# A change to a kernel

A Trainium2 kernel in raw Bass. Each change is traced through the code before it is run; then its result is given, and at the end why.

## The inputs

From the reference program:

~~~python
kernel_name = 'mk_seq_preln_d1_jaxref_r8_6cd500'
~~~

The reference program's inputs, by name, type and shape:

~~~text
L0_attn_x: float32 [4, 512, 256]
L0_attn_Wq: float32 [256, 256]
L0_attn_Wk: float32 [256, 256]
L0_attn_Wv: float32 [256, 256]
L0_attn_Wo: float32 [256, 256]
L0_attn_lq1: float32 [8]
L0_attn_lk1: float32 [8]
L0_attn_lq2: float32 [8]
L0_attn_lk2: float32 [8]
L0_ffn_router_weight: float32 [16, 256]
L0_ffn_e_bias: float32 [16]
L0_ffn_w_up: float32 [16, 256, 128]
L0_ffn_w_down: float32 [16, 128, 256]
L0_ffn_shared_up: float32 [256, 512]
L0_ffn_shared_down: float32 [512, 256]
~~~

## The kernel

This version passes the check below. Parts that the changes do not touch are left out, as marked.

~~~python
import math
from contextlib import ExitStack
from collections import namedtuple
import concourse.bass as bass
from concourse import mybir
F32 = mybir.dt.float32
F32R = mybir.dt.float32r
BF16 = mybir.dt.bfloat16
ALU = mybir.AluOpType
ACT = mybir.ActivationFunctionType
AX = mybir.AxisListType
P = 128
LAMBDA_INIT = 0.8 - 0.6 * math.exp(-0.3 * 12)
EPS = 1e-5
GROUPS = 4
# ... lines 16 to 23 left out
def allocator(nc, stack, where, block=""):
    def tensor(name, shape, dt=F32):
        where[name] = stack.enter_context(nc.sbuf_tensor(block + name, list(shape), dt))
# ... lines 27 to 33 left out
def chained(eng, semaphore, base=0):
    count = [0]
    def link(ins):
        count[0] += 1
        ins.then_inc(semaphore, 1)
        eng.wait_ge(semaphore, base + count[0])
    link.count = count
    return link
def stand(eng, passed):
    eng.sem_inc(passed, 1)
# ... lines 44 to 47 left out
def entries(buf, first, n):
    return buf[:, bass.ds(first, n), :]
def entry(buf, at):
    return entries(buf, at, 1).rearrange("p a s -> p (a s)")
def store_parts(sp, D, K, S, b):
    for m in range(D.KC):
        n = D.G // D.KC
        steps = slice(b * D.G + m * n, b * D.G + (m + 1) * n)
        for dst, at, low in ((S.q, 4 * b + m, 2), (S.k, 4 * b + D.KC + m, 1)):
            sp.dma_start(dst[steps, :, :, low].rearrange("g s r t -> (g s r) t").bitcast(F32),
                         K.part_l[:, at, :].bitcast(F32)).then_inc(K.parts_stored, 16)
            places = slice(0, 2) if low == 2 else slice(0, 3, 2)
            sp.dma_start(dst[steps, :, :, places].rearrange("g s r c t -> (g s r) c t").bitcast(F32),
                         K.part_h[:, at, :].bitcast(F32).unsqueeze(1).to_broadcast([P, 2, D.T])
                         ).then_inc(K.parts_stored, 16)
    sp.dma_start(S.v[b * D.G:(b + 1) * D.G].rearrange("g p w -> p g w"),
# ... lines 64 to 79 left out
def project(nc, D, K, S):
    B, T, E, TB, KC, G, HD, VD, VW = D.B, D.T, D.E, D.TB, D.KC, D.G, D.HD, D.VD, D.VW
    made = {}
    with ExitStack() as st:
# ... lines 84 to 91 left out
        tensor("std", [P, TB])
        tensor("rstd", [P, TB])
# ... lines 94 to 104 left out
        sems("passed lam_loaded eps_set ident_set ones_set masks_set rings_set w_high w_low table_in dve_step var_ready "
             "std_ready xn_ready xT_turned xTh_ready xTl_ready qk_done v_done ph_ready pl_ready "
             "v_copied lam_dot lam_exped")
        M = named(made)
        LN_STEPS = 2 * TB
# ... lines 110 to 132 left out
        def _(act):
# ... lines 134 to 140 left out
            def spread(b):
                act.wait_ge(M.var_ready, b + 1)
                act.activation(M.std[:, :], M.mv[:, :, 1], ACT.Sqrt, bias=K.eps_col[:, 0:1]
                               ).then_inc(M.std_ready, 1)
# ... lines 145 to 154 left out
            def values(b):
                act.wait_ge(M.v_done, b + 3)
                for t in range(TB):
                    act.copy(K.v_stage[:, bass.ds(b, 1), :, t, :, 0:VD].rearrange("p o g h d -> p (o g) h d"),
                             M.ps_v[t // 2][:, (t % 2) * E:(t % 2 + 1) * E].rearrange(
                                 "p (g h d) -> p g h d", g=G, d=VD)).then_inc(M.v_copied, 1)
# ... lines 161 to 180 left out
        def _(pool):
# ... lines 182 to 189 left out
            pool.affine_select(out=K.ident[:, :], in_=K.ident[:, :], pattern=[[-1, P]],
                               compare_op=ALU.is_equal, fill=0.0, base=0,
# ... lines 192 to 205 left out
            pool.affine_select(out=K.mask_b[:, :, :], in_=K.mask_b[:, :, :], pattern=[[0, 4], [1, P]],
                               compare_op=ALU.is_gt, fill=0.0, base=0,
                               channel_multiplier=-1).then_inc(M.masks_set, 1)
            pool.affine_select(out=K.ident_b[:, :], in_=K.ident_b[:, :], pattern=[[-1, P]],
                               compare_op=ALU.is_equal, fill=0.0, base=0,
# ... lines 211 to 215 left out
        def _(dve):
            def x_tile(b, t):
                return entry(M.x, b * TB + t)
            def norm(b):
                for t in range(TB):
                    if isinstance(b, int) and b == 0:
                        dve.wait_ge(x_loaded[t], 16)
                    dve.bn_stats(M.stats[:, t, :], x_tile(b, t)).then_inc(M.dve_step, 1)
                dve.wait_ge(M.dve_step, LN_STEPS * b + TB)
                stand(dve, M.passed)
                for t in range(TB):
                    dve.bn_aggr(M.mv[:, t, :], M.stats[:, t, :]).then_inc(
                        M.var_ready if t == TB - 1 else M.dve_step, 1)
                dve.wait_ge(M.std_ready, b + 1)
                dve.reciprocal(M.rstd[:, :], M.std[:, :]).then_inc(M.dve_step, 1)
                dve.wait_ge(M.dve_step, LN_STEPS * b + 2 * TB)
                dve.wait_ge(M.xT_turned, b + 1)
                for t in range(TB):
                    dve.tensor_scalar(M.xn[:, t, :], x_tile(b, t), M.mv[:, t, 0:1],
                                      M.rstd[:, t:t + 1], ALU.subtract, ALU.mult).then_inc(M.xn_ready, 1)
            def turned_low(b):
                for c in range(KC):
                    dve.wait_ge(M.xTh_ready, KC * b + c + 1)
                    at = KC * (b % 2) + c
                    dve.tensor_tensor(entry(M.xT_l, at), M.ps_t[c][:, :], entry(M.xT_h, at).bitcast(F32),
                                      ALU.subtract).then_inc(M.xTl_ready, 1)
            def parts_low(b):
                for c in range(4):
                    dve.wait_ge(M.ph_ready, 4 * b + c + 1)
                    dve.scalar_tensor_tensor(entry(K.part_l, 4 * b + c), M.ps_qk[c][:, :],
                                             D.SCALE if c < KC else 1.0,
                                             entry(K.part_h, 4 * b + c).bitcast(F32), ALU.mult,
                                             ALU.subtract).then_inc(M.pl_ready, 1)
            norm(0)
            for b in range(1, B):
                dve.wait_ge(x_loaded[TB - 1 + b], 16)
            turned_low(0)
            with dve.Fori(0, B - 1) as b:
                norm(b + 1)
                parts_low(b)
                turned_low(b + 1)
            parts_low(B - 1)
            link = chained(dve, M.dve_step, LN_STEPS * B)
            dve.wait_ge(M.lam_loaded, 64)
            pairs = M.lam_in[:, :, :].rearrange("p (a two) d -> p a two d", two=2)
            link(dve.tensor_tensor(M.lam_pr[:, :, :], pairs[:, :, 0, :], pairs[:, :, 1, :], ALU.mult))
            dve.tensor_reduce(M.lam_sum[:, :], M.lam_pr[:, :, :], AX.X, ALU.add).then_inc(M.lam_dot, 1)
            dve.wait_ge(M.lam_exped, 1)
            link(dve.tensor_tensor(K.neg_lam[:, :], M.lam_exp[:, 1:2], M.lam_exp[:, 0:1], ALU.subtract))
            link(dve.tensor_scalar(K.neg_lam[:, :], K.neg_lam[:, :], -LAMBDA_INIT, None, ALU.add))
        @block.tensor
        def _(pe):
            pe.wait_ge(M.ident_set, 2)
            def turn(b):
                pe.wait_ge(M.xTl_ready, KC * b + KC)
                for t in range(TB):
                    pe.wait_ge(M.xn_ready, TB * b + t + 1)
                    for c in range(KC):
                        ins = pe.transpose(M.ps_t[c][:, t * P:(t + 1) * P],
                                           M.xn[:, t, c * P:(c + 1) * P], K.ident[:, :])
                ins.then_inc(M.xT_turned, 1)
            def queries_keys(b, j):
                pe.wait_ge(M.xTl_ready, KC * b + 2 * KC)
                pe.wait_ge(M.pl_ready, 4 * b + 4)
                for part in range(4):
                    n, m = part // KC, part % KC
                    if m == 0:
                        pe.wait_ge(M.w_low, n + 1)
                    for c in range(KC):
                        ins = matmul3(pe, M.ps_qk[part][:, :],
                                      [w[:, n, c, m * P:(m + 1) * P] for w in (M.w_h, M.w_l)],
                                      [x[:, KC * j + c, :] for x in (M.xT_h, M.xT_l)],
                                      start=c == 0, stop=c == KC - 1)
                    ins.then_inc(M.qk_done, 1)
            def values(b, j):
                pe.wait_ge(M.w_low, 3)
                pe.wait_ge(M.v_copied, 4 * b + 4)
                for t in range(TB):
                    for c in range(KC):
                        ins = matmul3(pe, M.ps_v[t // 2][:, (t % 2) * E:(t % 2 + 1) * E],
                                      [x[:, KC * j + c, t * P:(t + 1) * P] for x in (M.xT_h, M.xT_l)],
                                      [w[:, 2, c, :] for w in (M.w_h, M.w_l)],
                                      start=c == 0, stop=c == KC - 1)
                ins.then_inc(M.v_done, 1)
            def pair(b, last=False):
                for j in range(2):
                    queries_keys(b + j, j)
                    if not (last and j == 1):
                        turn(b + j + 1)
                    values(b + j, j)
            turn(0)
            with pe.Fori(0, B // 2 - 1) as r:
                pair(2 * r)
            pair(B - 2, last=True)
def mix_tensors(D, tensor):
    H = D.G * 2 * D.TB
    tensor("square", [P, H, D.VD])
    tensor("mean_sq", [P, H])
    tensor("head_std", [P, H])
    tensor("head_rstd", [P, H])
    tensor("normed", [P, D.TB, D.E])
    tensor("stats", [P, D.TB, 6])
    tensor("mv", [P, D.TB, 2])
    tensor("std", [P, D.TB])
    tensor("rstd", [P, D.TB])
def heads_T(K, low, c):
# ... lines 322 to 330 stand in the diff
                   scale=1.0 / D.VD).then_inc(K.head_std_ready, 1)
def heads_high(act, D, K, M, b):
    act.wait_ge(K.heads_turned, b + 1)
    for c in range(D.KC):
        act.copy(heads_T(K, 0, c), M.ps_t[c][:, :]).then_inc(K.aTh_ready, 1)
def spread(act, D, K, M, b):
    act.wait_ge(K.var_ready, b + 1)
    act.activation(M.std[:, :], M.mv[:, :, 1], ACT.Sqrt, bias=K.eps_col[:, 0:1]
                   ).then_inc(K.std_ready, 1)
def rows_high(act, D, K, M, b):
    act.wait_ge(K.rows_turned, b + 2)
# ... lines 342 to 394 stand in the diff
def turn_heads(pe, D, K, M, b):
    pe.wait_ge(K.heads_normed, D.TB * b + D.TB)
    pe.wait_ge(K.y_ready, 2 * b + 2)
    turn(pe, D, K, M, K.heads_turned)
def turn_rows(pe, D, K, M, b):
    pe.wait_ge(K.rows_normed, D.TB * b + D.TB)
    turn(pe, D, K, M, K.rows_turned)
def turn(pe, D, K, M, semaphore):
    for c in range(D.KC):
        for t in range(D.TB):
            ins = pe.transpose(M.ps_t[c][:, t * P:(t + 1) * P],
                               M.normed[:, t, c * P:(c + 1) * P], K.ident[:, :])
    ins.then_inc(semaphore, 1)
def project_heads(pe, D, K, M, b):
    pe.wait_ge(K.aTl_ready, D.KC * b + D.KC)
    pe.wait_ge(K.comb_copied, b + 1)
    for t in range(D.TB):
        for c in range(D.KC):
            ins = matmul3(pe, M.ps_x[t // 2][:, (t % 2) * D.E:(t % 2 + 1) * D.E],
                          [heads_T(K, low, c)[:, t * P:(t + 1) * P] for low in range(2)],
                          [w[:, c, :] for w in (K.wo_h, K.wo_l)],
                          start=c == 0, stop=c == D.KC - 1)
    ins.then_inc(K.projected, 1)
def attend(nc, D, K, S):
    T, TB, VD, VW, SH, ROWS, HD, STEPS = D.T, D.TB, D.VD, D.VW, D.SH, D.ROWS, D.HD, D.STEPS
    RING, E, KC, NS, NX = D.RING, D.E, D.KC, D.NS, D.NX
    ROUNDS = STEPS // RING
    made = {}
    with ExitStack() as st:
        tensor, banks, sems = allocator(nc, st, made, "attend_")
        tensor("weights", [P, 2, 2 * E])
        tensor("m_rows", [2 * SH, 2, T], F32R)
        tensor("probs", [P, 5, 2, 512])
        tensor("pv_copy", [P, T])
        tensor("sums_pv", [P, 2, TB, SH, VW])
        tensor("recip", [P, 2, TB, 2, 2])
        tensor("first", [P, TB, 2, VD])
        tensor("second", [P, TB, 2, VD])
        tensor("neg_max", [P, TB, SH])
        tensor("neg_max2", [P, TB, 2, SH], F32R)
        made["ps_s"] = st.enter_context(nc.psum_tensor("ps_s", [P, 2, 2, 512], F32))
        banks("ps_m", 2)
        made["ps_t"] = made["ps_x"] = made["ps_m"]
        banks("ps_pv", 1)
        banks("ps_turn", 1)
        mix_tensors(D, tensor)
        weights_loaded = [st.enter_context(nc.semaphore(f"weights_loaded{j}")) for j in range(2)]
        m_loaded = [st.enter_context(nc.semaphore(f"m_loaded{j}")) for j in range(RING)]
        sems("passed pv_zeroed s_filled exp_done max_filled max_read max_step max_halves m_turned "
             "m_copied weights_high weights_low cut_done pv_stage pv_copied out_turned acc_stored recip_step recip_ready parts_ready mixed")
        M = named(made)
        def chunk(u):
            if u < 2:
                return [(n, 2 * u + n, 0, 0) for n in range(2)]
            if u < 4:
                return [(n, 2 * (u - 2) + n, kb, col) for n in range(2) for kb, col in ((1, 0), (3, 384))]
            return [(s // 2, s, 2, 256 * (s % 2)) for s in range(SH)]
        CHUNKS = 5
        WEIGHT_ROUNDS = NX // RING
        FILLS = [(3, [s]) for s in range(SH)] + [(2, [s]) for s in range(SH)] + [(1, [0, 1]), (1, [2, 3])] \
            + [(0, list(range(SH)))]
        NF = len(FILLS)
        block = st.enter_context(nc.Block())
        @block.sync
        def _(sp):
            def load_weights(n, j):
                sp.wait_ge(M.weights_low, n + 1)
                up, down = M.weights[:, j % 2, 0:E], M.weights[:, j % 2, E:2 * E]
                if isinstance(n, int):
                    sources = S.shared_up[:, n * P:(n + 1) * P], S.shared_down[n * P:(n + 1) * P, :]
                else:
                    e = bass.ds(n - NS, 1)
# ... lines 467 to 507 left out
        def _(pool):
# ... lines 509 to 511 left out
            pool.sem_inc(K.rows_turned, 1)
            def split_low(n, j):
                at = entry(K.ffn_h, n), entry(K.ffn_l, n)
                pool.wait_ge(M.weights_high, n + 1)
                pool.tensor_tensor(at[1], M.weights[:, j % 2, :], at[0].bitcast(F32), ALU.subtract
                                   ).then_inc(M.weights_low, 1)
            def cut(view):
                pool.affine_select(out=view, in_=view, pattern=[[0, SH], [1, P]], compare_op=ALU.is_ge,
                                   fill=0.0, base=0, channel_multiplier=-1).then_inc(M.cut_done, 1)
            def mix(i, j):
# ... lines 522 to 524 left out
                for n, o in enumerate((M.first, M.second)):
                    pool.tensor_tensor(o[:, :, :, :], pv[:, :, :, n, 0:VD],
                                       M.recip[:, j % 2, :, :, n].unsqueeze(3).to_broadcast([P, TB, 2, VD]),
                                       ALU.mult).then_inc(M.parts_ready, 1)
                pool.wait_ge(M.parts_ready, 2 * i + 2)
                pool.tensor_tensor(entry(K.attn, i), M.first[:, :, :, :].rearrange("p t h d -> p (t h d)"),
                                   M.second[:, :, :, :].rearrange("p t h d -> p (t h d)"), ALU.add
                                   ).then_inc(M.mixed, 1)
            def step(i, j, first=False, weights=True):
                pool.wait_ge(M.exp_done, CHUNKS * i + 2 + 2)
                stand(pool, M.passed)
                cut(M.probs[:, 0:2].rearrange("p u n q -> p (u n) q")[:, :, 0:P])
                pool.wait_ge(M.exp_done, CHUNKS * i + 4 + 2)
                stand(pool, M.passed)
# ... lines 539 to 542 left out
                stand(pool, M.passed)
                halves = M.probs[:, 4].rearrange("p n (a q) -> p (n a) q", a=2)
                cut(halves[:, :, 0:P])
# ... lines 546 to 557 left out
            for j in range(RING):
                step(STEPS - RING + j, j, weights=False)
                if j == 0:
                    square(pool, D, K, M, 0)
# ... lines 562 to 616 left out
        def _(dve):
# ... lines 618 to 620 left out
            def reduce(i, j, f, first=False):
                tile, heads = FILLS[f]
# ... lines 623 to 625 left out
                dve.tensor_reduce(M.neg_max[:, tile, heads[0]:heads[-1] + 1],
                                  M.ps_m[(NF * j + f) % 2][:, 0:len(heads) * (tile + 1) * P]
                                  .rearrange("p (s k) -> p s k", s=len(heads)),
                                  AX.X, ALU.max, negate=True).then_inc(M.max_read, 1)
            def halves(i, first=False):
# ... lines 631 to 638 left out
            def store(i, j):
# ... lines 640 to 647 left out
                dve.reciprocal(r.rearrange("p t h two -> p t (h two)"), M.sums_pv[:, j % 2, :, :, VD]
# ... lines 649 to 651 left out
                dve.tensor_scalar(odd, odd, K.neg_lam[:, 0:1], None, ALU.mult).then_inc(M.recip_ready, 1)
            def step(i, j, first=False, last=False):
                ahead = not (last and j >= RING - 2)
                if last and j == 2:
                    head_scale(dve, D, K, M, 0)
                    norm_heads(dve, D, K, M, 0)
# ... lines 658 to 662 left out
                if ahead:
                    halves(i + 2)
                if last and j == 1:
                    mean_square(dve, D, K, M, 0)
                if last and j == 2:
                    heads_low(dve, D, K, M, 0)
                if last and j == 3:
                    add_rows(dve, D, K, M, 0)
                    row_stats(dve, D, K, M, 0)
                    norm_rows(dve, D, K, M, 0)
            for i in range(2):
                for f in range(NF):
                    reduce(i, i, f, first=i == 0)
                halves(i, first=i == 0)
# ... lines 677 to 684 left out
            rows_low(dve, D, K, M, 0)
        @block.tensor
        def _(pe):
# ... lines 688 to 701 left out
            def maxima(i, j, f):
                tile, heads = FILLS[f]
# ... lines 704 to 706 left out
                for n, s in enumerate(heads):
# ... lines 708 to 710 left out
                diagonal = ps[:, 0:len(heads) * n_k].rearrange("p (s k) -> p s k", s=len(heads))
                pe.matmul(diagonal[:, :, n_k - P:n_k], K.ident_b[:, :], K.mask_b[:, 0:len(heads), :],
# ... lines 713 to 802 left out
def experts(nc, D, K, S):
    B, T, E, TB, KC, G, VD, NE, NX, NS = D.B, D.T, D.E, D.TB, D.KC, D.G, D.VD, D.NE, D.NX, D.NS
    GS = NE // GROUPS
    made = {}
    with ExitStack() as st:
# ... lines 808 to 811 left out
        tensor("logitsT", [NE, T])
        tensor("combT", [NE, T])
        tensor("score", [P, TB, NE])
        tensor("biased", [P, TB, NE])
        tensor("pair_sums", [P, TB * GROUPS, 6])
        tensor("group_score", [P, TB, GROUPS])
        tensor("group_mask", [P, TB, GROUPS])
        tensor("top_val", [P, TB])
        tensor("top_key", [P, TB, NE])
        tensor("first_hot", [P, TB, NE])
        tensor("second_hot", [P, TB, NE])
        tensor("order", [P, NE])
        tensor("comb", [P, TB, NE])
# ... lines 825 to 835 left out
        sems("passed order_set rw_turned rw_high rw_low rw_zeroed "
             "logits_done logits_copied logits_turned scored comb_ready comb_turned comb_stored "
             "up_done relu_done weighted act_done high_done low_done down_done out_copied out_turned y_stored")
        M = named(made)
        def later(what, b, n, last):
            if n < NX:
                what(b, n)
            elif not last:
                what(b + 1, n - NX)
        def activate(eng, b, n):
            k = NX * b + n
            if n < NS:
                eng.wait_ge(M.relu_done, k + 1 + 2)
                eng.wait_ge(M.low_done, k + 1)
                left = M.relu[:, n % 2, :]
            else:
                eng.wait_ge(M.weighted, NE * b + n - NS + 1 + 4)
                left = M.act[:, n % 2, :]
            eng.tensor_tensor(M.act[:, n % 2, :], left, M.relu[:, n % 2, :], ALU.mult
                              ).then_inc(M.act_done, 1)
        def low(eng, b, n):
            k = NX * b + n
            eng.wait_ge(M.high_done, k + 1 + 2)
            eng.wait_ge(M.down_done, k + 1)
            eng.tensor_tensor(M.act_l[:, n % 2, :], M.act[:, n % 2, :], M.act_h[:, n % 2, :].bitcast(F32),
                              ALU.subtract).then_inc(M.low_done, 1)
        block = st.enter_context(nc.Block())
        @block.sync
        def _(sp):
            def store_comb(b):
                sp.wait_ge(K.comb_copied, b + 2)
                sp.dma_start(S.comb[:, bass.ds(b * T, T)], M.combT[:, :]).then_inc(M.comb_stored, 16)
                sp.wait_ge(M.comb_stored, 16 * b + 32)
                stand(sp, M.passed)
            def load_weight(b, e):
                sp.wait_ge(M.weighted, NE * b + e + 1)
                sp.dma_start(M.weight[:, e % 4, :],
                             S.comb[e:e + 1, bass.ds(b * T, T)].rearrange("o t -> (o t)").partition_broadcast(P)
                             ).then_inc(weight_loaded[e % 4], 16)
            def store_out(b, pair):
                sp.wait_ge(K.y_ready, 2 * b + pair + 1 + 4)
                sp.dma_start(S.out.rearrange("b (t p) e -> p (b t) e", p=P)[:, bass.ds(b * TB + 2 * pair, 2), :],
                             M.y[:, pair]).then_inc(M.y_stored, 16)
            store_comb(0)
            def batch(b, first=False, last=False):
                for e in range(NE):
                    load_weight(b, e)
                    if e == 4 and not first:
                        store_out(b - 1, 0)
                        store_out(b - 1, 1)
                if not last:
                    store_comb(b + 1)
            batch(0, first=True)
            with sp.Fori(1, B - 1) as b:
                batch(b)
            batch(B - 1, last=True)
            store_out(B - 1, 0)
            store_out(B - 1, 1)
            sp.wait_ge(M.y_stored, 16 * 2 * B + 16)
        @block.gpsimd
        def _(pool):
            pool.sem_inc(M.weighted, 4)
            pool.sem_inc(M.y_stored, 16)
            pool.sem_inc(M.comb_turned, 1)
            pool.sem_inc(M.comb_stored, 16)
            pool.sem_inc(M.relu_done, 2)
            pool.sem_inc(M.out_copied, KC)
            def weigh(b, n):
                e = n - NS
                k = NX * b + n
                pool.wait_ge(M.relu_done, k + 1 + 2)
                pool.wait_ge(weight_loaded[e % 4], 16 * ((NE // 4) * b + e // 4 + 1))
                pool.wait_ge(M.low_done, k + 1)
                pool.tensor_tensor(M.act[:, n % 2, :], M.relu[:, n % 2, :], M.weight[:, e % 4, :],
                                   ALU.mult).then_inc(M.weighted, 1)
            pool.memset(M.rw_h[:, :, :].bitcast(F32), 0.0).then_inc(M.rw_zeroed, 1)
# ... lines 912 to 933 stand in the diff
            with pool.Fori(1, B - 1) as b:
                batch(b)
            batch(B - 1, last=True)
        @block.scalar
        def _(act):
            act.sem_inc(M.low_done, 2)
            act.sem_inc(M.down_done, 2)
            act.sem_inc(M.act_done, 2)
            act.sem_inc(M.out_turned, 2)
            def copy_logits(b):
                act.wait_ge(M.logits_done, b + 1)
                act.copy(M.logitsT[:, :], M.ps_x[0][0:NE, :]).then_inc(M.logits_copied, 1)
            def score(b):
                act.wait_ge(M.logits_turned, b + 1)
                act.activation(M.score[:, :, :].rearrange("p t e -> p (t e)"),
                               M.ps_x[1][:, 0:TB * NE], ACT.Sigmoid).then_inc(M.scored, 1)
            def copy_comb(b):
                act.wait_ge(M.comb_turned, b + 2)
                act.wait_ge(M.comb_stored, 16 * b + 16)
                act.copy(M.combT[:, :], M.ps_x[0][0:NE, :]).then_inc(K.comb_copied, 1)
            def relu(b, n):
                k = NX * b + n
                act.wait_ge(M.up_done, k + 1)
                act.wait_ge(M.act_done, k + 1)
                act.activation(M.relu[:, n % 2, :], M.ps_h[n % 2][:, :], ACT.Relu).then_inc(M.relu_done, 1)
            def high(b, n):
                k = NX * b + n
                act.wait_ge(M.act_done, k + 1 + 2)
                act.wait_ge(M.down_done, k + 1)
                act.copy(M.act_h[:, n % 2, :], M.act[:, n % 2, :]).then_inc(M.high_done, 1)
            def copy_out(b):
                act.wait_ge(M.down_done, NX * b + NX + 2)
                act.wait_ge(M.out_turned, 2 * b + 2)
                for c in range(KC):
                    act.copy(M.outT[:, c, :], M.ps_o[c][:, :]).then_inc(M.out_copied, 1)
            relu(0, 0)
            act.wait_ge(M.rw_turned, 1)
            act.wait_ge(M.rw_zeroed, 2)
            act.copy(M.rw_h[:, :, 0:NE], M.ps_x[0][:, 0:KC * NE].rearrange("p (c e) -> p c e", c=KC)
                     ).then_inc(M.rw_high, 1)
            relu(0, 1)
            high(0, 0)
            copy_logits(0)
            score(0)
            def batch(b, first=False, last=False):
                for n in range(NX):
                    later(relu, b, n + 2, last)
                    later(high, b, n + 1, last)
                    if first and n == 2:
                        copy_comb(0)
                        head_spread(act, D, K, M, 1)
                    if not last:
                        if n == 1 and not first:
                            head_spread(act, D, K, M, b + 1)
                        if n == 4:
                            heads_high(act, D, K, M, b + 1)
                        if n == 8:
                            spread(act, D, K, M, b + 1)
                        if n == 10:
                            rows_high(act, D, K, M, b + 1)
                        if n == 11:
                            copy_logits(b + 1)
                        if n == 12:
                            score(b + 1)
                        if n == 19:
                            copy_comb(b + 1)
                copy_out(b)
            batch(0, first=True)
            with act.Fori(1, B - 1) as b:
                batch(b)
            batch(B - 1, last=True)
        @block.vector
        def _(dve):
# ... lines 1007 to 1057 stand in the diff
                                      ).then_inc(M.comb_ready, 1)
            def add_out(b, pair):
                dve.wait_ge(M.out_turned, 2 * b + pair + 1 + 2)
                dve.wait_ge(M.y_stored, 32 * b + 16)
                rows = entries(K.x_sb, b * TB + 2 * pair, 2)
                dve.tensor_tensor(M.y[:, pair].rearrange("p t e -> p (t e)"),
                                  rows.rearrange("p t e -> p (t e)"), M.ps_t[pair][:, :], ALU.add
                                  ).then_inc(K.y_ready, 1)
            dve.sem_inc(M.high_done, 2)
            dve.wait_ge(M.rw_high, 1)
            dve.tensor_tensor(M.rw_l[:, :, 0:NE], M.ps_x[0][:, 0:KC * NE].rearrange("p (c e) -> p c e", c=KC),
# ... lines 1069 to 1103 stand in the diff
            batch(B - 1, last=True)
            add_out(B - 1, 0)
            add_out(B - 1, 1)
        @block.tensor
        def _(pe):
            def logits(b):
                pe.wait_ge(K.xTl_ready, KC * b + KC)
                pe.wait_ge(K.var_ready, b + 1)
                for c in range(KC):
                    ins = matmul3(pe, M.ps_x[0][:, :], [w[:, c, :] for w in (M.rw_h, M.rw_l)],
                                  [rows_T(K, b, low, c) for low in range(2)],
                                  start=c == 0, stop=c == KC - 1)
                ins.then_inc(M.logits_done, 1)
            def turn_logits(b):
                pe.wait_ge(M.logits_copied, b + 1)
                stand(pe, M.passed)
                for t in range(TB):
                    ins = pe.transpose(M.ps_x[1][:, t * NE:(t + 1) * NE],
                                       M.logitsT[:, t * P:(t + 1) * P], K.ident[0:NE, 0:NE])
                ins.then_inc(M.logits_turned, 1)
            def turn_comb(b):
                pe.wait_ge(M.comb_ready, b + 1)
                for t in range(TB):
                    ins = pe.transpose(M.ps_x[0][0:NE, t * P:(t + 1) * P], M.comb[:, t, :], K.ident[:, :])
                ins.then_inc(M.comb_turned, 1)
            def up(b, n):
                pe.wait_ge(M.relu_done, NX * b + n + 1)
                for c in range(KC):
                    ins = matmul3(pe, M.ps_h[n % 2][:, :], [w[:, n, c * P:(c + 1) * P] for w in (K.ffn_h, K.ffn_l)],
                                  [rows_T(K, b, low, c) for low in range(2)],
                                  start=c == 0, stop=c == KC - 1)
                ins.then_inc(M.up_done, 1)
            def down(b, n):
                if n == 0:
                    pe.wait_ge(M.out_copied, KC * b + KC)
                pe.wait_ge(M.low_done, NX * b + n + 1 + 2)
                for c in range(KC):
                    ins = matmul3(pe, M.ps_o[c][:, :],
                                  [w[:, n, E + c * P:E + (c + 1) * P] for w in (K.ffn_h, K.ffn_l)],
                                  [a[:, n % 2, :] for a in (M.act_h, M.act_l)],
                                  start=n == 0, stop=n == NX - 1)
                ins.then_inc(M.down_done, 1)
            def turn_out(b, pair):
                pe.wait_ge(M.out_copied, KC * b + 2 * KC)
                for t in range(2):
                    for c in range(KC):
                        ins = pe.transpose(M.ps_t[pair][:, t * E + c * P:t * E + (c + 1) * P],
                                           M.outT[:, c, (2 * pair + t) * P:(2 * pair + t + 1) * P],
                                           K.ident[:, :])
                ins.then_inc(M.out_turned, 1)
            up(0, 0)
            pe.wait_ge(K.router_loaded, 32)
            for c in range(KC):
                ins = pe.transpose(M.ps_x[0][:, c * NE:(c + 1) * NE], K.rw_raw[:, c * P:(c + 1) * P],
                                   K.ident[0:NE, 0:NE])
            ins.then_inc(M.rw_turned, 1)
            up(0, 1)
            pe.wait_ge(M.rw_low, 1)
            logits(0)
            turn_logits(0)
            def batch(b, first=False, last=False):
                for n in range(NX):
                    later(up, b, n + 2, last)
                    if not first and n < 2:
                        turn_out(b - 1, n)
                    if first and n == 3:
                        turn_comb(0)
                    if not last:
                        if n == 4:
                            turn_heads(pe, D, K, M, b + 1)
                        if n == 6:
                            project_heads(pe, D, K, M, b + 1)
# ... lines 1176 to 1190 left out
def layer_kernel(nc, x, wq, wk, wv, wo, lq1, lk1, lq2, lk2, router_w, e_bias, w_up, w_down,
                 shared_up, shared_down, out):
    D, S = Shapes(), Tensors()
    kept = {}
    D.B, D.T, D.E = x.shape
    D.HD = lq1.shape[0]
    D.VD = 2 * D.HD
    D.VW = D.VD + 1
    D.KC = D.E // P
    D.TB = D.T // P
    D.SH = 4
    D.ROWS = D.SH * D.HD
    D.G = D.E // D.ROWS
    D.STEPS = D.B * D.G
    D.NE = router_w.shape[0]
    D.NS = shared_up.shape[1] // P
    D.NX = D.NS + D.NE
    D.SCALE = D.HD ** -0.5
    assert D.KC == 2 and D.TB == 4 and D.ROWS == 32 and w_up.shape[2] == P and D.STEPS % 4 == 0 and D.NS == 4 and D.B == 4
# ... lines 1210 to 1212 left out
    D.MIX_STEPS = 4 + 2 * D.TB + 35
    D.RING = 4
# ... lines 1215 to 1217 left out
    S.comb = nc.dram_tensor("comb_rows", [D.NE, D.B * D.T], F32, kind="Internal").ap()
    with ExitStack() as ctx:
        tensor, _, _ = allocator(nc, ctx, kept)
        tensor("attn", [P, D.STEPS, D.TB * 2 * D.VD])
# ... lines 1222 to 1224 left out
        tensor("ffn_h", [P, D.NX, 2 * D.E], F32R)
        tensor("ffn_l", [P, D.NX, 2 * D.E], F32R)
        tensor("eps_col", [P, 1])
        tensor("neg_lam", [P, 1])
        with ExitStack() as attention:
# ... lines 1230 to 1237 left out
            tensor("v_stage", [P, D.B, D.G, D.TB, 2, D.VW])
            kept["x_sb"] = kept["v_stage"][:].rearrange("p b g t h w -> p (b g t h w)")[
                :, 0:D.B * D.TB * D.E].rearrange("p (n e) -> p n e", e=D.E)
            for name in ("x_loaded squared mean_ready head_std_ready dve_step heads_normed heads_turned "
                         "aTh_ready aTl_ready projected var_ready std_ready rows_normed rows_turned "
                         "xTh_ready xTl_ready y_ready comb_copied router_loaded").split():
                kept[name] = attention.enter_context(nc.semaphore("mix_" + name))
            tensor("rw_raw", [D.NE, D.E])
            tensor("bias", [P, D.NE])
# ... lines 1247 to 1256 left out
def kernel(**inputs):
# ... lines 1258 to 1263 left out
    for name in _INS:
        a = _np.ascontiguousarray(inputs[name])
        arrays[f"in_{name}_dram"] = a
        args.append(nc.dram_tensor(f"in_{name}_dram", a.shape, _mybir.dt.from_np(a.dtype), kind="ExternalInput").ap())
    shape = inputs['L0_attn_x'].shape
    out = nc.dram_tensor("out_0_dram", shape, _mybir.dt.float32, kind="ExternalOutput").ap()
# ... lines 1270 to 1272 left out
~~~

## The check

Each version is built for the chip and then run in the instruction-level simulator with its race detector on. The run must end, and the outputs must be finite and agree with the reference within bounds. A version can fail by a data race, a semaphore race, a deadlock, NaN or inf, wrong values, a read of memory that it has not written, or a refusal by the build. The simulator fills memory that was never written with NaN and refuses most reads of bytes that still belong to an earlier tile. The race detector takes semaphore waits and drains, with what follows from them, as order. Queue order serves between TensorE's matmuls and transposes, except in the row-tile case below; on another engine it does not order a compute instruction's write after an earlier compute instruction's read, whatever the distance. It also counts as data races, when nothing orders them, two engines on one PSUM bank and 32-partition quadrant, reads included; two matmuls from different row tiles of one tiling mode into one bank and quadrant; and two Pool instructions in which different Q7 cores both read or both write the same 16 partitions, the cores being counted from each operand's start partition. A wait on an engine's compute instruction covers its earlier compute instructions. Most reads of SBUF or PSUM bytes last written under another tensor's name are refused, padding included.

## Change 1, to the kernel above

~~~diff
--- before.py
+++ after.py
@@ -322,9 +322,14 @@
     return K.q_ring[:, 0, 2 * low + c, :]
 def rows_T(K, b, low, c):
     return K.q_ring[:, bass.ds(1 + b % 2, 1), 2 * low + c, :].rearrange("p o t -> p (o t)")
-def square(pool, D, K, M, b):
-    heads = entries(K.attn, b * D.G, D.G).rearrange("p g (x d) -> p (g x) d", d=D.VD)
-    pool.tensor_tensor(M.square[:, :, :], heads, heads, ALU.mult).then_inc(K.squared, 1)
+def tiles_of(D, halves):
+    return [t for h in halves for t in range(h * D.TB // 2, (h + 1) * D.TB // 2)]
+def square(pool, D, K, M, b, halves=(0, 1)):
+    n = D.G // 2
+    for h in halves:
+        heads = entries(K.attn, b * D.G + h * n, n).rearrange("p g (x d) -> p (g x) d", d=D.VD)
+        x = M.square.shape[1] // 2
+        pool.tensor_tensor(M.square[:, h * x:(h + 1) * x, :], heads, heads, ALU.mult).then_inc(K.squared, 1)
 def head_spread(act, D, K, M, b):
     act.wait_ge(K.mean_ready, b + 1)
     act.activation(M.head_std[:, :], M.mean_sq[:, :], ACT.Sqrt, bias=K.eps_col[:, 0:1],
@@ -342,53 +347,58 @@
     for c in range(D.KC):
         act.copy(rows_T(K, b, 0, c), M.ps_t[c][:, :]).then_inc(K.xTh_ready, 1)
 def mean_square(dve, D, K, M, b):
-    dve.wait_ge(K.squared, b + 1)
+    dve.wait_ge(K.squared, 2 * b + 2)
     dve.tensor_reduce(M.mean_sq[:, :], M.square[:, :, :], AX.X, ALU.add).then_inc(K.mean_ready, 1)
 def head_scale(dve, D, K, M, b):
     link = chained(dve, K.dve_step, D.MIX_STEPS * b)
     dve.wait_ge(K.head_std_ready, b + 1)
     link(dve.reciprocal(M.head_rstd[:, :], M.head_std[:, :]))
     link(dve.tensor_scalar(M.head_rstd[:, :], M.head_rstd[:, :], 1.0 - LAMBDA_INIT, None, ALU.mult))
-def norm_heads(dve, D, K, M, b):
-    dve.wait_ge(K.rows_turned, b + 1)
+def norm_heads(dve, D, K, M, b, halves=(0, 1)):
+    if 0 in halves:
+        dve.wait_ge(K.rows_turned, b + 1)
     heads = entries(K.attn, b * D.G, D.G).rearrange("p g (t h d) -> p g t h d", t=D.TB, d=D.VD)
     scale = M.head_rstd[:, :].rearrange("p (g t h) -> p g t h", t=D.TB, h=2)
-    for t in range(D.TB):
+    for t in tiles_of(D, halves):
         dve.tensor_tensor(M.normed[:, t, :].rearrange("p (g h d) -> p g h d", g=D.G, d=D.VD),
                           heads[:, :, t], scale[:, :, t].unsqueeze(3).to_broadcast([P, D.G, 2, D.VD]),
                           ALU.mult).then_inc(K.heads_normed, 1)
-def heads_low(dve, D, K, M, b):
-    for c in range(D.KC):
+def heads_low(dve, D, K, M, b, halves=(0, 1)):
+    for c in halves:
         dve.wait_ge(K.aTh_ready, D.KC * b + c + 1)
         dve.tensor_tensor(heads_T(K, 1, c), M.ps_t[c][:, :], heads_T(K, 0, c).bitcast(F32),
                           ALU.subtract).then_inc(K.aTl_ready, 1)
-def add_rows(dve, D, K, M, b):
+def add_rows(dve, D, K, M, b, halves=(0, 1)):
     dve.wait_ge(K.x_loaded, 16 * b + 16)
     dve.wait_ge(K.projected, b + 1)
-    for pair in range(2):
+    for pair in halves:
         rows = entries(K.x_sb, b * D.TB + 2 * pair, 2).rearrange("p t e -> p (t e)")
         dve.tensor_tensor(rows, rows, M.ps_x[pair][:, :], ALU.add).then_inc(K.dve_step, 1)
-def row_stats(dve, D, K, M, b):
+def row_stats(dve, D, K, M, b, halves=(0, 1)):
     base = D.MIX_STEPS * b + 2
-    dve.wait_ge(K.dve_step, base + 2)
-    stand(dve, M.passed)
-    for t in range(D.TB):
+    if 0 in halves:
+        dve.wait_ge(K.dve_step, base + 2)
+        stand(dve, M.passed)
+    for t in tiles_of(D, halves):
         dve.bn_stats(M.stats[:, t, :], entry(K.x_sb, b * D.TB + t)).then_inc(K.dve_step, 1)
+    if 1 not in halves:
+        return
     dve.wait_ge(K.dve_step, base + 2 + D.TB)
     stand(dve, M.passed)
     for t in range(D.TB):
         dve.bn_aggr(M.mv[:, t, :], M.stats[:, t, :]).then_inc(
             K.var_ready if t == D.TB - 1 else K.dve_step, 1)
-def norm_rows(dve, D, K, M, b):
-    dve.wait_ge(K.std_ready, b + 1)
-    dve.reciprocal(M.rstd[:, :], M.std[:, :]).then_inc(K.dve_step, 1)
-    dve.wait_ge(K.dve_step, D.MIX_STEPS * b + 4 + 2 * D.TB)
-    dve.wait_ge(K.heads_turned, b + 1)
-    for t in range(D.TB):
+def norm_rows(dve, D, K, M, b, halves=(0, 1)):
+    if 0 in halves:
+        dve.wait_ge(K.std_ready, b + 1)
+        dve.reciprocal(M.rstd[:, :], M.std[:, :]).then_inc(K.dve_step, 1)
+        dve.wait_ge(K.dve_step, D.MIX_STEPS * b + 4 + 2 * D.TB)
+        dve.wait_ge(K.heads_turned, b + 1)
+    for t in tiles_of(D, halves):
         dve.tensor_scalar(M.normed[:, t, :], entry(K.x_sb, b * D.TB + t), M.mv[:, t, 0:1],
                           M.rstd[:, t:t + 1], ALU.subtract, ALU.mult).then_inc(K.rows_normed, 1)
-def rows_low(dve, D, K, M, b):
-    for c in range(D.KC):
+def rows_low(dve, D, K, M, b, halves=(0, 1)):
+    for c in halves:
         dve.wait_ge(K.xTh_ready, D.KC * b + c + 1)
         dve.tensor_tensor(rows_T(K, b, 1, c), M.ps_t[c][:, :], rows_T(K, b, 0, c).bitcast(F32),
                           ALU.subtract).then_inc(K.xTl_ready, 1)
@@ -912,22 +922,27 @@
             pool.memset(M.rw_l[:, :, :].bitcast(F32), 0.0).then_inc(M.rw_zeroed, 1)
             for e in range(NE):
                 pool.memset(M.order[:, e:e + 1], float(NE - e)).then_inc(M.order_set, 1)
-            def next_square(b):
+            def next_square(b, half):
                 pool.wait_ge(K.mean_ready, b + 1)
-                square(pool, D, K, M, b + 1)
+                square(pool, D, K, M, b + 1, halves=(half,))
             def shared(b):
                 activate(pool, b, 0)
                 for n in range(NS):
                     if n + 1 < NS:
                         activate(pool, b, n + 1)
                     low(pool, b, n)
-                    if n == 1:
-                        next_square(b)
+                    if n < 2:
+                        next_square(b, n)
             def batch(b, first=False, last=False):
                 if first:
                     shared(b)
-                elif not last:
-                    next_square(b)
+                else:
+                    for n in range(NS):
+                        if n < 2 and not last:
+                            next_square(b, n)
+                        if n == 0:
+                            pool.wait_ge(M.act_done, NX * b + 2)
+                        activate(pool, b, n)
                 for n in range(NS, NX):
                     weigh(b, n)
             batch(0, first=True)
@@ -1007,51 +1022,62 @@
             STEPS = D.MIX_STEPS
             def over(x, n):
                 return x[:, :].unsqueeze(2).to_broadcast([P, TB, n])
-            def top(link, vals, n, hot):
+            def top_keys(link, vals, n):
                 key = M.top_key[:, :, 0:n]
                 link(dve.tensor_reduce(M.top_val[:, :], vals, AX.X, ALU.max))
                 link(dve.tensor_tensor(key, vals, over(M.top_val, n), ALU.is_equal))
                 link(dve.tensor_tensor(key, key, M.order[:, 0:n].unsqueeze(1).to_broadcast([P, TB, n]), ALU.mult))
+            def top_hot(link, n, hot):
+                key = M.top_key[:, :, 0:n]
                 link(dve.tensor_reduce(M.top_val[:, :], key, AX.X, ALU.max))
                 link(dve.tensor_tensor(hot, key, over(M.top_val, n), ALU.is_equal))
             def top_one(link, vals, n, hot):
-                top(link, vals, n, hot)
+                top_hot(link, n, hot)
                 link(dve.scalar_tensor_tensor(vals, hot, FAR, vals, ALU.mult, ALU.add))
-            def top_other(link, vals, n, hot, both):
-                top(link, vals, n, hot)
+            def top_other(link, n, hot, both):
+                top_hot(link, n, hot)
                 link(dve.tensor_tensor(both, both, hot, ALU.add))
             def route(b, part):
-                done = [0, 6, 12, 19, 25, 31][part]
+                done = [0, 3, 6, 9, 12, 15, 19, 22, 25, 28, 31, 34][part]
                 link = chained(dve, K.dve_step, STEPS * b + 4 + 2 * TB + done)
                 groups = [hot[:, :, 0:GROUPS] for hot in (M.first_hot, M.second_hot)]
                 chosen, other = M.first_hot[:, :, :], M.second_hot[:, :, :]
+                s = M.biased[:, :, :].rearrange("p t (g k) -> p (t g) k", g=GROUPS)
+                def pair_sum(at, d):
+                    link(dve.tensor_tensor(M.pair_sums[:, :, at:at + GS - d], s[:, :, 0:GS - d],
+                                           s[:, :, d:GS], ALU.add))
                 if part == 0:
                     dve.wait_ge(M.scored, b + 1)
                     link(dve.tensor_tensor(M.biased[:, :, :], M.score[:, :, :],
                                            K.bias[:, :].unsqueeze(1).to_broadcast([P, TB, NE]), ALU.add))
-                    s = M.biased[:, :, :].rearrange("p t (g k) -> p (t g) k", g=GROUPS)
-                    for at, d in ((0, 1), (3, 2), (5, 3)):
-                        link(dve.tensor_tensor(M.pair_sums[:, :, at:at + GS - d], s[:, :, 0:GS - d],
-                                               s[:, :, d:GS], ALU.add))
+                    pair_sum(0, 1)
+                    pair_sum(3, 2)
+                elif part == 1:
+                    pair_sum(5, 3)
                     link(dve.tensor_reduce(M.group_score[:, :, :].rearrange("p t g -> p (t g)"),
                                            M.pair_sums[:, :, :], AX.X, ALU.max))
                     link(dve.tensor_copy(M.group_mask[:, :, :], M.group_score[:, :, :]))
-                elif part == 1:
+                elif part in (2, 4):
+                    top_keys(link, M.group_mask[:, :, :], GROUPS)
+                elif part == 3:
                     top_one(link, M.group_mask[:, :, :], GROUPS, groups[0])
-                elif part == 2:
-                    top_other(link, M.group_mask[:, :, :], GROUPS, groups[1], groups[0])
+                elif part == 5:
+                    top_other(link, GROUPS, groups[1], groups[0])
                     link(dve.tensor_tensor(
                         M.biased[:, :, :].rearrange("p t (g k) -> p t g k", g=GROUPS),
                         M.biased[:, :, :].rearrange("p t (g k) -> p t g k", g=GROUPS),
                         groups[0].unsqueeze(3).to_broadcast([P, TB, GROUPS, GS]), ALU.mult))
-                elif part == 3:
+                elif part in (6, 8):
+                    top_keys(link, M.biased[:, :, :], NE)
+                elif part == 7:
                     top_one(link, M.biased[:, :, :], NE, chosen)
-                elif part == 4:
-                    top_other(link, M.biased[:, :, :], NE, other, chosen)
-                else:
+                elif part == 9:
+                    top_other(link, NE, other, chosen)
+                elif part == 10:
                     link(dve.tensor_tensor(chosen, chosen, M.score[:, :, :], ALU.mult))
                     link(dve.tensor_reduce(M.top_val[:, :], chosen, AX.X, ALU.add))
                     link(dve.tensor_scalar(M.top_val[:, :], M.top_val[:, :], 1e-20, None, ALU.add))
+                else:
                     link(dve.reciprocal(M.top_val[:, :], M.top_val[:, :]))
                     dve.wait_ge(M.comb_turned, b + 1)
                     dve.tensor_tensor(M.comb[:, :, :], chosen, over(M.top_val, NE), ALU.mult
@@ -1069,35 +1095,30 @@
                               M.rw_h[:, :, 0:NE].bitcast(F32), ALU.subtract).then_inc(M.rw_low, 1)
             dve.wait_ge(M.order_set, NE)
             dve.wait_ge(K.router_loaded, 32)
-            for part in range(6):
+            for part in range(12):
                 route(0, part)
             def batch(b, first=False, last=False):
+                def next_mix(n, half):
+                    stages = {3: norm_heads, 4: heads_low, 6: add_rows, 7: row_stats, 9: norm_rows, 10: rows_low}
+                    if n == 0 and half == 0:
+                        mean_square(dve, D, K, M, b + 1)
+                    if n == 2 and half == 0:
+                        head_scale(dve, D, K, M, b + 1)
+                    if n in stages:
+                        stages[n](dve, D, K, M, b + 1, halves=(half,))
+                    if 13 <= n < 19:
+                        route(b + 1, 2 * (n - 13) + half)
                 for n in range(NX):
                     if not (first and n + 1 < NS):
                         later(lambda b, n: low(dve, b, n), b, n + 1, last)
-                    if not (first and n + 2 < NS):
-                        later(lambda b, n: activate(dve, b, n), b, n + 2, last)
+                    if not last:
+                        next_mix(n, 0)
+                    if NS <= n + 2 < NX:
+                        activate(dve, b, n + 2)
                     if n in (1, 2) and not first:
                         add_out(b - 1, n - 1)
                     if not last:
-                        if n == 0:
-                            mean_square(dve, D, K, M, b + 1)
-                        if n == 2:
-                            head_scale(dve, D, K, M, b + 1)
-                        if n == 3:
-                            norm_heads(dve, D, K, M, b + 1)
-                        if n == 4:
-                            heads_low(dve, D, K, M, b + 1)
-                        if n == 6:
-                            add_rows(dve, D, K, M, b + 1)
-                        if n == 7:
-                            row_stats(dve, D, K, M, b + 1)
-                        if n == 9:
-                            norm_rows(dve, D, K, M, b + 1)
-                        if n == 10:
-                            rows_low(dve, D, K, M, b + 1)
-                        if 13 <= n < 19:
-                            route(b + 1, n - 13)
+                        next_mix(n, 1)
             batch(0, first=True)
             with dve.Fori(1, B - 1) as b:
                 batch(b)
~~~

### Trace

1. The diff, hunk by hunk.
- `square` is cut in two halves over K.attn and M.square, with one `squared` increment each. `tiles_of` is new.
- `mean_square` waits for `2 * b + 2`. `norm_heads`, `heads_low`, `add_rows`, `row_stats`, `norm_rows` and `rows_low` take `halves`.
- Pool in `experts`: `next_square(b, half)`. Batches b >= 1 run `activate(pool, b, n)` for n = 0..3 behind a new wait on `act_done`.
- `route` goes from 6 to 12 parts, with a new `done` table.
- DVE batch: `next_mix(n, 0)` comes before `activate(n + 2)`, `next_mix(n, 1)` after `add_out`. DVE activates only n+2 from NS to NX-1.

2. Shapes. E = KC·128 = 256, ROWS = 32, so G = 8; TB = 4, H = 64. Each half of `square` reads 4 entries of 8 groups, 32 rows, and writes `square[:, 0:32]` or `[:, 32:64]`: equal and disjoint. `tiles_of` gives [0,1] and [2,3]. `for c in halves` covers KC = 2 and `for pair in halves` covers both pairs. The attend calls use the default (0, 1), so every tile is still handled there.

3. Are the `squared` counts right? Attend's `square(..., 0)` adds 2, and `mean_square(0)` waits for 2. Batch 0 makes 4, and `mean_square(1)` waits for 4. Each half waits `mean_ready >= b + 1`, so `mean_square(b)` has finished with M.square before either half is overwritten. Both increments come from Pool. Closed.

4. Are the `dve_step` counts right? `head_scale` 2, `add_rows` 2, `bn_stats` 4, `bn_aggr` 3 (the last goes to `var_ready`), `rstd` 1: 12 = 4 + 2·TB. Route parts: 3,3,3,3,3,4,3,3,3,3,3,1; prefix sums 0,3,6,9,12,15,19,22,25,28,31,34 equal the table, total 35 = MIX_STEPS − 12. Part 1 is one pair sum, a reduce and a copy; part 5 is 2 + 1 + 1. `row_stats` half 1 waits base+2+4 after all four `bn_stats`; half 0 returns before the aggregation. `top_keys` leaves its key in `top_key`, which only `top_hot` touches next; each link waits for its own instruction. Nothing lost.

5. Who increments `act_done`, and in what order? With NX = NS + NE (ACT's `n == 19` and groups of 4 suggest 20; the arithmetic uses 20), the start value is 2 from ACT's `sem_inc`. In batch 0 Pool does 0..3 and DVE 4..19. For b = 1 Pool waits `act_done >= 22`, which is all 20 activations, DVE's (0,19) included; only then does it do (1,0)..(1,3). DVE's `activate(1, 4)` waits `weighted >= 16 + 1 + 4`, given by `weigh(1, 4)`, which stands behind Pool's four activations; a wait on a compute instruction covers its engine's earlier compute instructions. So both handovers are ordered, and relu's `k + 1` and high's `k + 3` keep meaning activations k−2 and k. b = 3 is alike. No semaphore race here.

6. Data of the moved activation. Pool's (1,0) writes `act[:, 0]`. Its last readers are high and low of (0,18): `low_done >= 21` with 2 preset means 19 lows, the last being 18, which itself waited for high 18. Its last writer is DVE's activate(0,18), covered by the `act_done` wait. Relu slot 0 holds (1,0): `relu_done >= 23` with preset 2. The slot is rewritten by relu(1,2) only at `act_done >= 23`, after the Pool read. `weigh(1,4)` waits `low_done >= 25`, low(1,2), before rewriting slot 0. All operands start at partition 0 in SBUF, which Pool may access. Clean.

7. Can Pool and DVE block each other at a batch boundary? DVE at batch 0, n = 19, runs low(1,0), which needs high(1,0), hence Pool's activate(1,0). Pool needs `mean_ready >= 2` (DVE batch 0, n = 0), activate(0,19) (DVE n = 17), low 18 (DVE n = 17), relu(1,0) (ACT at n = 18, needing activate 18 from DVE n = 16). All precede. At batch 1, n = 0, DVE's low(1,1) needs Pool's activate(1,1), which needs low(0,19), already issued and completing; the second square half lies before it, so `mean_square(2)` follows. No cycle.

8. First batch: DVE at n = 0 waits `squared >= 4`. Pool's order is activate 0, 1, low 0, half 0, activate 2, low 1, half 1. That needs high 1 and relu 2 from ACT at n = 0, and nothing from DVE's loop. At n = 2 DVE now runs `head_scale(1)` before activate 4. ACT's `head_spread(1)` follows relu 4 (activate 2), high 3 (activate 3, Pool) and `copy_comb(0)`; PE's `turn_comb(0)` comes at n = 3 after up 5, which needs relu 3, and needs the route done before the loop. None needs activate 4. Closed.

9. Some of the other stages now ahead of activate(n+2). n = 4: `heads_low` needs ACT's n = 4 with relu 6 (activate 4) and high 5 (activate 5, DVE n = 3). n = 6: `add_rows` needs `project_heads`, after up 8, which needs relu 6. n = 9: `spread` at ACT n = 8 needs high 9, activate 9 from DVE n = 7. n = 10: `rows_high` needs high 11, activate 11 from n = 9. n = 13: `score` at ACT n = 12 needs high 13, activate 13 from n = 11. n = 18: part 11 needs the earlier `turn_comb`. PE's `turn_rows` and next-batch `logits` placement is left out; no printed line ties them to activate(n+2).

10. Do split stages expose a buffer or bank? Between halves DVE adds only an activation on `act`/`relu`, or `add_out` at n = 1, 2, when only the half-0 `head_scale` is live. `heads_low` c = 1 still waits `aTh_ready`; `turn_rows` waits for all four `rows_normed`. `add_rows` pair 1 reads `ps_x[1]` before `var_ready`, on which logits wait. `norm_rows` half 0 waits `heads_turned` before `normed` is rewritten, and half 1 follows it on DVE. Ordered.

11. Weighing. No printed fault. The riskiest new access is Pool's write of `act[:, n % 2]` in batches b >= 1, closed by `pool.wait_ge(M.act_done, NX * b + 2)` with the `low_done` wait in `activate`. The forecast is that it passes; the remaining doubt sits in the omitted PE lines.

Verdict before the run: it passes the check (chance of passing: 86 in 100).

### Result

The version passed the check.

## Why change 1 passed

A near version failed with a semaphore race:

~~~text
SemaphoreRace: Activation (I-5225) waits for semaphore $210 experts_act_done >= 22, which can be met by Pool (I-4854) (incremented it to 22) and also by DVE (I-5844) (incremented it to 23): on hardware the wait may pass after either.
~~~

From that version to this one:

~~~diff
--- before.py
+++ after.py
@@ -941,4 +941,6 @@
                         if n < 2 and not last:
                             next_square(b, n)
+                        if n == 0:
+                            pool.wait_ge(M.act_done, NX * b + 2)
                         activate(pool, b, n)
                 for n in range(NS, NX):
~~~

The easiest break is the handover of `act_done` from DVE to Pool at a batch boundary. The message's 22 fits NX = 20. ACT's `sem_inc` presets 2, so 22 must mean all activations through (0,19).

Pool's `activate(pool, 1, 0)` waits only for relu(1,0), at `relu_done >= 23`, and low(0,18), at `low_done >= 21`. Relu(1,0) itself needs `act_done >= 21`, which is activation 18. Nothing there covers DVE's activate(0,19), so either engine could supply the 22nd count. That is the near version's message: Pool to 22, DVE to 23. The instruction waiting is likely `high(0, 19)` or `relu(1, 1)`; both compute 22. Passing early, the former could copy `act[:, 1]` before `activate(0, 19)` has written it, the latter overwrite `relu[:, 1]` still to be read; no chip run is shown.

The added `pool.wait_ge(M.act_done, NX * b + 2)` at n = 0 holds Pool until DVE has finished the previous batch's activations. The return handover is closed by DVE's `weighted` wait in `activate`, met by `weigh(b, 4)`, which Pool issues after its four activations. Before change 1, DVE did every activation after batch 0's first four, so that boundary had one incrementing engine.

The deciding rule comes from the message: a wait must not be meetable by either of two unordered increments.

The trace in hindsight. The forecast was right. Step 5 decided it: it read `act_done >= 22` as all 20 activations, DVE's (0,19) included, and found the opposite handover in `weighted`. Step 9 lists part 11 among the stages ahead of `activate(n + 2)`, but part 11 runs in `next_mix(n, 1)`, and n = 18 has no activation; its need for the earlier `turn_comb` is read rightly. Step 9 left the omitted PE placement of `turn_rows` and the next `logits` open; step 11 repeated that doubt. The pass settles it for the simulator only.

To carry over. When part of a counted sequence moves to another engine, check at each handover that the new engine's first increment is ordered after the old engine's last, or after the waits that count that last one. Waits that reach only the item before last do not do this.
